# A change to a kernel

A Trainium2 kernel in raw Bass. Each change is traced through the code before it is run; then its result is given, and at the end why.

## The inputs

From the reference program:

~~~python
kernel_name = 'mk_sandwich_d1_jaxref_r8_0aab4e'
~~~

The reference program's inputs, by name, type and shape:

~~~text
L0_attn_input_states: float32 [4, 512, 512]
L0_attn_in_proj_w: float32 [18560, 512]
L0_attn_conv_w: float32 [10240, 1, 4]
L0_attn_conv_b: float32 [10240]
L0_attn_dt_bias: float32 [128]
L0_attn_A_log: float32 [128]
L0_attn_D: float32 [128]
L0_attn_norm_w: float32 [8192]
L0_attn_out_w: float32 [512, 8192]
L0_ffn_gate_w: float32 [8, 512]
L0_ffn_base_w: float32 [512, 512]
L0_ffn_base_b: float32 [512]
L0_ffn_lora_A: float32 [8, 16, 512]
L0_ffn_lora_B: float32 [8, 512, 16]
~~~

## The kernel

This version passes the check below. Parts that the changes do not touch are left out, as marked.

~~~python
from contextlib import ExitStack
import concourse.bass as bass
from concourse import mybir
F32 = mybir.dt.float32
F32R = mybir.dt.float32r
BF16 = mybir.dt.bfloat16
U32 = mybir.dt.uint32
ALU = mybir.AluOpType
ACT = mybir.ActivationFunctionType
P = 128
BATCH, SEQ, HID = 4, 512, 512
TOKENS = BATCH * SEQ
TILES = TOKENS // P
HEADS, HD, NS, GROUPS = 128, 64, 128, 8
HG = HEADS // GROUPS
HH = HG // 2
GW = HG * HD
HW = HH * HD
INTER = HEADS * HD
TAPS = 4
KT = HID // P
UT = 256
CU = UT // P
UNITS = TOKENS // UT
XC = GW // P
CT = XC + 2
GI = CU * 2
ITEMS = CT + GI
ORDER = [("tile", 0), ("tile", 1), ("tile", 2), ("tile", 3), ("tile", 4), ("gate", 0), ("tile", 5), ("tile", 6),
         ("gate", 1), ("tile", 7), ("tile", 8), ("tile", 9), ("gate", 2), ("gate", 3)]
AT_TILE = [ORDER.index(("tile", j)) for j in range(CT)]
AT_GATE = [ORDER.index(("gate", k)) for k in range(GI)]
NPRE = 4
STEPS = CU * 2
PAR = CT * (TAPS + 1) + XC
NARR = 5
WG = 2 * KT
PIECES = ([("c", j) for j in range(7)] + [("g", p) for p in range(WG)] + [("c", j) for j in range(7, CT)]
          + [("o", j) for j in range(XC)])
EPS = 1e-5
E, TOPK, RANK = 8, 2, 16
ER = E * RANK
SCALING = 32.0 / 16.0
DT, WDL, EC, CUM, DD = range(NARR)
def phase_inputs(nc, a, dr):
    with ExitStack() as ctx:
        def sb(name, shape, dt=F32):
            return ctx.enter_context(nc.sbuf_tensor(name, shape, dt))
        def pb(name):
            return ctx.enter_context(nc.psum_tensor(name, [P, 512], F32))
        def sem(name):
            return ctx.enter_context(nc.semaphore(name))
# ... lines 53 to 68 left out
        W = GROUPS * TILES * HG
# ... lines 70 to 110 left out
        NB = W // 512
        with nc.Block() as block:
            @block.sync
            def _(sp):
                sp.dma_start(wdt[:, :, :], a["wdt"]).then_inc(par_in, 16)
                for src, dst in ((a["dt_bias"], bias_b), (a["a_log"], alog_b), (a["d"], d_b)):
                    sp.dma_start(dst[:, :], src.partition_broadcast(P)).then_inc(par_in, 16)
                def load(t, i):
                    sp.dma_start(xin[:, i, :], x_v[bass.ds(t * P, P), :]).then_inc(x_in[i], 16)
                def store(n, i):
                    sp.wait_ge(lo_done, 2 * n + i + 1)
                    sp.dma_start(dr["xt"][bass.ds(n, 1), :, :, :, i * P:(i + 1) * P]
                                 .rearrange("o p l k t -> (o p) (l k) t"),
                                 xhl[:, i, :, :, :].rearrange("p l k t -> p (l k) t").bitcast(F32)).then_inc(xt_out[i], 16)
                load(0, 0)
                load(1, 1)
                with sp.Fori(0, TILES // 2 - 1) as n:
                    for i in range(2):
                        sp.wait_ge(normed, 2 * n + i + 1)
                        load(2 * n + 2 + i, i)
                        store(n, i)
                for i in range(2):
                    store(TILES // 2 - 1, i)
                sp.wait_ge(zeroed, 1)
                for t in range(TILES):
                    sp.dma_start(dr["acc"][t, :, :], zero[:, :]).then_inc(zero_out, 16)
                sp.wait_ge(v, 11 + 3)
                for g in range(GROUPS):
                    sp.dma_start(dr["tok"][g].rearrange("u p c a h -> p u (c a h)"),
                                 tok[:, g * TILES:(g + 1) * TILES, :, :]
                                 .rearrange("p (u c) a h -> p u (c a h)", c=CU)).then_inc(last_out, 16)
                sp.wait_ge(cum_t, NB + NB)
                for n in range(W // P):
                    sp.dma_start(dr["cum"][n * P:(n + 1) * P, :], cumT[:, n * P:(n + 1) * P]).then_inc(last_out, 16)
                sp.wait_ge(last_out, 16 * (GROUPS + W // P))
                sp.wait_ge(zero_out, 16 * TILES)
                sp.wait_ge(xt_out[0], 16 * (TILES // 2))
                sp.wait_ge(xt_out[1], 16 * (TILES // 2))
            @block.gpsimd
            def _(pool):
                pool.memset(zero[:, :], 0.0).then_inc(zeroed, 1)
                pool.memset(ident[:, :], 0.0).then_inc(consts, 1)
                pool.memset(incl[:, :], 1.0).then_inc(consts, 1)
                pool.memset(rest[:, :], 1.0).then_inc(consts, 1)
                pool.wait_ge(consts, 4)
                pool.affine_select(out=ident[:, :], in_=ident[:, :], compare_op=ALU.not_equal, fill=1.0,
                                   base=0, pattern=[[-1, P]], channel_multiplier=1).then_inc(consts, 1)
                pool.affine_select(out=incl[:, :], in_=incl[:, :], compare_op=ALU.is_ge, fill=0.0,
                                   base=0, pattern=[[1, P]], channel_multiplier=-1).then_inc(consts, 1)
                pool.affine_select(out=rest[:, :], in_=rest[:, :], compare_op=ALU.is_gt, fill=0.0,
                                   base=0, pattern=[[-1, P]], channel_multiplier=1).then_inc(consts, 1)
                with pool.Fori(0, TILES // 2) as n:
                    for i in range(2):
                        pool.wait_ge(stat, 4 * n + 2 * i + 2)
                        pool.tensor_tensor(rstd[:, i, :], mv[:, i, 1:2], eps_t[:, :], ALU.add).then_inc(var_eps, 1)
                        pool.wait_ge(var_eps, 2 * n + i + 1)
                        pool.tensor_tensor(rstd[:, i, :], rstd[:, i, :], mhalf[:, :], ALU.pow).then_inc(rstd_done, 1)
# ... lines 168 to 244 left out
            def _(act):
                with act.Fori(0, TILES // 2) as n:
                    for i in range(2):
                        act.wait_ge(turned, 2 * n + i + 1)
                        act.wait_ge(xt_out[i], 16 * n)
                        act.activation(xhl[:, i, 0, :, :].rearrange("p k t -> p (k t)"), pT[i][:, :],
                                       ACT.Copy).then_inc(hi_done, 1)
                act.wait_ge(v, 1)
                act.activation(e[:, :], e[:, :], ACT.Exp, scale=-1.0).then_inc(s, 1)
                act.wait_ge(v, 2)
                act.activation(ln[:, :], u[:, :], ACT.Ln).then_inc(s, 1)
                act.activation(a_b[:, :], alog_b[:, :], ACT.Exp).then_inc(s, 1)
                act.wait_ge(cum_t, NB)
                act.activation(tok[:, :, EC, :], cum[:, :].rearrange("p (n h) -> p n h", h=HG),
                               ACT.Exp).then_inc(s, 1)
                for n in range(NB):
                    act.wait_ge(cum_mm, NB)
                    last = act.activation(u[:, n * 512:(n + 1) * 512], pRn[n], ACT.Exp)
                last.then_inc(s, 1)
            @block.tensor
            def _(pe):
                pe.wait_ge(consts, 7)
                pe.wait_ge(par_in, 64)
                with pe.Fori(0, TILES // 2) as n:
                    for i in range(2):
                        pe.wait_ge(normed, 2 * n + i + 1)
                        for k in range(KT):
                            mm = pe.transpose(pT[i][:, k * P:(k + 1) * P], xn[:, i, k * P:(k + 1) * P], ident[:, :])
                        mm.then_inc(turned, 1)
                        pe.wait_ge(copied, 2 * n + i + 1)
                        for k in range(KT):
                            mm = pe.matmul(pD[i][:, 0:HEADS], xnT[:, i, k, :], wdt[:, k, :],
                                           start=(k == 0), stop=(k == KT - 1))
                        mm.then_inc(dt_mm, 1)
                pe.wait_ge(v, 12)
                pe.wait_ge(dt_raw, TILES)
                for n in range(NB):
                    part = slice(n * 512, (n + 1) * 512)
                    if n >= 2:
                        pe.wait_ge(cum_t, n - 1)
                    pe.matmul(pRn[n], rest[:, :], dA[:, part], start=True, stop=True)
                    pe.matmul(pC[n % 2][:, :], incl[:, :], dA[:, part], start=True, stop=True).then_inc(cum_mm, 1)
                pe.wait_ge(cum_t, NB)
                for n in range(NB):
                    if n >= 2:
                        pe.wait_ge(cum_t, NB + n - 1)
                    for j in range(512 // P):
                        c = n * 512 + j * P
                        mm = pe.transpose(pC[n % 2][:, j * P:(j + 1) * P], cum[:, c:c + P], ident[:, :])
                    mm.then_inc(cum_mm, 1)
def phase_mixer(nc, a, dr):
    with ExitStack() as ctx:
        def sb(name, shape, dt=F32):
            return ctx.enter_context(nc.sbuf_tensor(name, shape, dt))
        def pb(name):
            return ctx.enter_context(nc.psum_tensor(name, [P, 512], F32))
        def sem(name):
            return ctx.enter_context(nc.semaphore(name))
# ... lines 303 to 319 left out
        S = sb("S", [P, STEPS, HH, P])
# ... lines 321 to 323 left out
        xdt = sb("xdt", [P, HW])
# ... lines 325 to 339 left out
        pX, pI, pY, pS, pG, pO = (pb(n) for n in ("pX", "pI", "pY", "pS", "pG", "pO"))
# ... lines 341 to 353 left out
        def step_n(q, s, k):
            return 2 * STEPS * q + STEPS * s + k + 1
        def item_n(q, s, i):
            return 2 * ITEMS * q + ITEMS * s + i + 1
        def conv_n(q, s, j):
            return 2 * CT * q + CT * s + j + 1
        def pre_of(s, j):
            return (CT * s + j) % NPRE
        def chunk_n(q, s, c):
            return 2 * CU * q + CU * s + c + 1
        def unit_n(q, s):
            return 2 * q + s + 1
        def earlier(unit, k=0):
            return k > 0 or unit[1] == 1 or not isinstance(unit[0], int) or unit[0] > 0
        def has_inter(s, k):
            return not (s == 0 and k < 2)
        def has_state(s, k):
            return not (s == 1 and k >= 2)
        def inter_n(q, s, k):
            return 6 * q + STEPS * s + k - 1
        def state_n(q, s, k):
            return 6 * q + STEPS * s + k + 1
        def decay_n(q, s, k):
            return 4 * q + STEPS * s + k - 1
        def head_bc(t):
            return t.unsqueeze(2).broadcast_to([P, HH, HD])
        def by_head(t):
            return t.rearrange("p (h d) -> p h d", h=HH)
        def tok_of(s, k, arr):
            h = (k % 2) * HH
            return tok[:, s, k // 2, arr, h:h + HH]
        def slots(eng, body):
            body(None, (0, 0), 0, 0, False)
            with eng.Fori(0, GROUPS - 1) as g:
                with eng.Fori(0, BATCH - 1) as v:
                    q = g * BATCH + v
                    body((q, 0), (q, 1), g, v, False)
                    body((q, 1), (q + 1, 0), g, v, False)
                q = g * BATCH + BATCH - 1
                body((q, 0), (q, 1), g, BATCH - 1, True)
                body((q, 1), (q + 1, 0), g, BATCH - 1, True)
            g = GROUPS - 1
            with eng.Fori(0, BATCH - 1) as v:
                q = v + g * BATCH
                body((q, 0), (q, 1), g, v, False)
                body((q, 1), (q + 1, 0), g, v, False)
            q = GROUPS * BATCH - 1
            body((q, 0), (q, 1), g, BATCH - 1, False)
            body((q, 1), None, g, BATCH - 1, False)
        def raw_of(kind, j):
            return raw[:, PIECES.index((kind, j)) % 2, :]
        def raw_n(g, kind, j):
            return 16 * (len(PIECES) // 2 * g + PIECES.index((kind, j)) // 2 + 1)
        def wc_part(l, j):
            return Wc[:, l, j, :, :].rearrange("p k c -> p (k c)")
        def wg_part(l, p):
            half, k = divmod(p, KT)
            return Wg[:, l, k, half * HW:(half + 1) * HW]
        def norm_of(j):
            return par[:, CT * (TAPS + 1) + j:CT * (TAPS + 1) + j + 1]
        with nc.Block() as block:
            @block.sync
            def _(sp):
                split_of = {"c": (wc_lo, CT), "g": (wg_lo, WG), "o": (wo_lo, XC)}
                source = {"c": a["wc"], "g": a["wg"], "o": a["wo"]}
                def load_w(g, *which):
                    for n in which:
                        kind, j = PIECES[n]
                        many = split_of[kind][1]
                        if n >= 2 or not isinstance(g, int):
                            old_kind, old = PIECES[n - 2]
                            old_split, old_many = split_of[old_kind]
                            sp.wait_ge(old_split, old_many * (g if n >= 2 else g - 1) + old + 1)
                        sp.dma_start(raw[:, n % 2, :], source[kind][bass.ds(g * many + j, 1), :, :]
                                     .rearrange("o p n -> (o p) n")).then_inc(w_in[n % 2], 16)
                def load_xt(b, s):
                    sp.dma_start(xT[:, s, :, :, :].rearrange("p l k t -> p (l k t)").bitcast(F32),
                                 dr["xt"][bass.ds(2 * b + s, 1)].rearrange("o p l k t -> (o p) (l k t)")
                                 ).then_inc(xt_in[s], 16)
                def load_tok(g, b, s):
                    sp.dma_start(tok[:, s, :, :, :].rearrange("p c a h -> p (c a h)"),
                                 dr["tok_f"][bass.ds(g * UNITS + 2 * b + s, 1)]
                                 .rearrange("o p n -> (o p) n")).then_inc(tok_in[s], 16)
                def load_cum(g, b, s, k):
                    row = g * TILES * HG + (b * 4 + 2 * s + k // 2) * HG + (k % 2) * HH
                    sp.dma_start(S[:, k, :, :].rearrange("p h i -> p (h i)"),
                                 dr["cum"][bass.ds(row, HH), :].rearrange("h i -> (h i)")
                                 .partition_broadcast(P)).then_inc(cum_in[k], 16)
                def load_acc(w, v, c):
                    q, s = w
                    if earlier(w):
                        sp.wait_ge(acc_out[c], 32 * q + 16 * s)
                    sp.dma_start(acc[:, c, :], dr["acc"][bass.ds(4 * v + 2 * s + c, 1)]
                                 .rearrange("o p n -> (o p) n")).then_inc(acc_in[c], 16)
                def store_acc(w, v, c):
                    q, s = w
                    sp.wait_ge(acc_ok, chunk_n(q, s, c))
                    sp.dma_start(dr["acc"][bass.ds(4 * v + 2 * s + c, 1)].rearrange("o p n -> (o p) n"),
                                 acc[:, c, :]).then_inc(acc_out[c], 16)
                def body(w, u, g, v, reload):
                    if w is None:
                        sp.dma_start(params[:, :, :], a["params"]).then_inc(par_in, 16)
                        load_xt(0, 0)
                        load_tok(0, 0, 0)
                        load_w(0, 0, 1, 2)
                        load_xt(0, 1)
                        load_w(0, *range(3, len(PIECES)))
                        for k in range(STEPS):
                            load_cum(0, 0, 0, k)
                        return
                    q, s = w
                    has_next = not isinstance(v, int) or v < BATCH - 1
                    final = not has_next and not reload
                    if reload and s == 0:
                        load_w(g + 1, 0, 1)
                    ug, ub = (g, v) if s == 0 else (g, v + 1) if has_next else (g + 1, 0)
                    if u is not None and not final:
                        sp.wait_ge(item, item_n(u[0], u[1], -1))
                        load_xt(v + 1 if has_next else 0, s)
                    if u is not None:
                        if earlier(w):
                            sp.wait_ge(g_ok, step_n(q, s, -1))
                        load_tok(ug, ub, 1 - s)
                    for c in range(CU):
                        load_acc(w, v, c)
                    for k in range(STEPS):
                        if u is not None:
                            sp.wait_ge(intra, step_n(q, s, k))
                            load_cum(ug, ub, 1 - s, k)
                        if k == 3:
                            store_acc(w, v, 0)
                        if reload:
                            load_w(g + 1, *([(), (2, 3), (4, 5), (6, 7, 8)] if s == 0 else
                                            [(9, 10, 11, 12), (13, 14), (15, 16), (17, 18, 19)])[k])
                    if reload and s == 1:
                        load_w(g + 1, *range(20, len(PIECES)))
                    store_acc(w, v, 1)
                slots(sp, body)
                for c in range(CU):
                    sp.wait_ge(acc_out[c], 16 * GROUPS * TILES // 2)
            @block.tensor
            def _(pe):
                def project(u, i, g, fresh):
                    q, s = u
                    if i == 0:
                        pe.wait_ge(xt_in[s], 16 * q + 16)
                    kind, j = ORDER[i]
                    if fresh:
                        if kind == "tile":
                            pe.wait_ge(wc_lo, CT * g + j + 1)
                        else:
                            pe.wait_ge(wg_lo, WG * g + KT * (1 + j % 2))
                    if earlier(u, i // 2):
                        pe.wait_ge(taken, item_n(q, s, i - 2))
                    A = pA[i % 2]
                    n = 0
                    for k in range(KT):
                        for wl, xl in ((0, 0), (0, 1), (1, 0)):
                            if kind == "tile":
                                mm = pe.matmul(A[:, 0:UT], Wc[:, wl, j, k, :], xT[:, s, xl, k, :],
                                               start=(n == 0), stop=(n == 3 * KT - 1))
                            else:
                                half, c = j % 2, j // 2
                                mm = pe.matmul(A[:, :], xT[:, s, xl, k, c * P:(c + 1) * P],
                                               Wg[:, wl, k, half * HW:(half + 1) * HW],
                                               start=(n == 0), stop=(n == 3 * KT - 1))
                            n += 1
                    mm.then_inc(item, 1)
                def turn_x(w, k):
                    q, s = w
                    if k == 0:
                        pe.wait_ge(silued, conv_n(q, s, 5))
                    if k == 1:
                        pe.wait_ge(silued, conv_n(q, s, CT - 1))
                    if earlier(w, k):
                        pe.wait_ge(x_copied, step_n(q, s, k - 1))
                    for j in range(4):
                        mm = pe.transpose(pX[:, j * P:(j + 1) * P],
                                          hsT[:, s, (k % 2) * 4 + j, (k // 2) * P:(k // 2 + 1) * P], ident[:, :])
                    mm.then_inc(turned, 1)
                def score(w):
                    q, s = w
                    pe.wait_ge(silued, conv_n(q, s, 1))
                    if earlier(w):
                        pe.wait_ge(state_ok, state_n(q, s, -1) if s == 1 else 6 * q)
                    for c in range(CU):
                        part = slice(c * P, (c + 1) * P)
                        pe.matmul(pS[:, c * P:(c + 1) * P], bcT[:, s, 0, part], bcT[:, s, 1, part],
                                  start=True, stop=True)
                    for c in range(CU):
                        part = slice(c * P, (c + 1) * P)
                        mm = pe.transpose(pS[:, (CU + c) * P:(CU + c + 1) * P], bcT[:, s, 0, part], ident[:, :])
                    mm.then_inc(bg, 1)
                def scan(w, k):
                    q, s = w
                    pe.wait_ge(xdt_ok, step_n(q, s, k))
                    pe.wait_ge(s_ok, step_n(q, s, k))
                    if earlier(w, k):
                        pe.wait_ge(y_ok, step_n(q, s, k - 1))
                    for h in range(HH):
                        mm = pe.matmul(pY[:, h * HD:(h + 1) * HD], S[:, k, h, :], xdt[:, h * HD:(h + 1) * HD],
                                       start=True, stop=True)
                    mm.then_inc(intra, 1)
                    if has_inter(s, k):
                        pe.wait_ge(state_ok, state_n(q, s, k - 2))
                        half = (k % 2) * HW
                        pe.matmul(pI[:, :], bcT[:, s, 1, (k // 2) * P:(k // 2 + 1) * P],
                                  state[:, half:half + HW], start=True, stop=True).then_inc(inter, 1)
                    if has_state(s, k):
                        pe.wait_ge(xw_ok, state_n(q, s, k))
                        if k == 0:
                            pe.wait_ge(bgc, unit_n(q, s))
                        else:
                            pe.wait_ge(state_ok, state_n(q, s, k - 1))
                        pe.matmul(pS[:, :], Bt[:, k // 2, :], xw[:, :], start=True, stop=True).then_inc(states, 1)
                def turn_g(w, k):
                    q, s = w
                    pe.wait_ge(g_ok, step_n(q, s, k))
                    if earlier(w, k):
                        pe.wait_ge(g_lo, step_n(q, s, k - 1))
                    for j in range(4):
                        mm = pe.transpose(pG[:, j * P:(j + 1) * P], gg[:, j * P:(j + 1) * P], ident[:, :])
                    mm.then_inc(g_turned, 1)
                def output(w, g, k):
                    q, s = w
                    if s == 0 and k < 2:
                        pe.wait_ge(wo_lo, XC * g + 4 * k + 4)
                    if k % 2 == 0 and earlier(w, k):
                        pe.wait_ge(acc_ok, chunk_n(q, s, k // 2 - 1))
                    pe.wait_ge(g_lo, step_n(q, s, k))
                    n = 0
                    for j in range(4):
                        for gl, wl in ((0, 0), (0, 1), (1, 0)):
                            mm = pe.matmul(pO[:, :], gT[:, gl, j, :], Wo[:, wl, (k % 2) * 4 + j, :],
                                           start=(k % 2 == 0 and n == 0), stop=(k % 2 == 1 and n == 11))
                            n += 1
                    mm.then_inc(o_mm, 1)
                def body(w, u, g, v, reload):
                    fresh = u is not None and u[1] == 0 and (w is None or reload)
                    ug = g if w is None else g + 1
                    def items(*which):
                        if u is not None:
                            for i in which:
                                project(u, i, ug, fresh)
                    if w is None:
                        items(*range(ITEMS))
                        score(u)
                        turn_x(u, 0)
                        return
                    scan(w, 0)
                    turn_x(w, 1)
                    items(0, 1, 2, 3)
                    scan(w, 1)
                    turn_x(w, 2)
                    turn_g(w, 0)
                    items(4, 5)
                    output(w, g, 0)
                    scan(w, 2)
                    turn_x(w, 3)
                    turn_g(w, 1)
                    items(6, 7, 8)
                    output(w, g, 1)
                    scan(w, 3)
                    turn_g(w, 2)
                    items(9, 10)
                    output(w, g, 2)
                    items(11)
                    turn_g(w, 3)
                    if u is not None:
                        score(u)
                        turn_x(u, 0)
                    items(12)
                    output(w, g, 3)
                    items(13)
                pe.wait_ge(consts, 4)
                slots(pe, body)
            @block.scalar
            def _(act):
                def hi_c(g, j, used):
                    n = PIECES.index(("c", j)) % 2
                    act.wait_ge(w_in[n], raw_n(g, "c", j))
                    if used is not None:
                        act.wait_ge(item, used)
                    act.activation(wc_part(0, j), raw_of("c", j), ACT.Copy).then_inc(wc_hi, 1)
                def hi_g(g, p, used):
                    act.wait_ge(w_in[PIECES.index(("g", p)) % 2], raw_n(g, "g", p))
                    if used is not None:
                        act.wait_ge(item, used)
                    act.activation(wg_part(0, p), raw_of("g", p), ACT.Copy).then_inc(wg_hi, 1)
                def hi_o(g, j, used):
                    if j == 0:
                        act.wait_ge(par_ok, g + 1)
                    act.wait_ge(w_in[PIECES.index(("o", j)) % 2], raw_n(g, "o", j))
                    if used is not None:
                        act.wait_ge(o_mm, used)
                    act.activation(Wo[:, 0, j, :], raw_of("o", j), ACT.Copy, scale=norm_of(j)).then_inc(wo_hi, 1)
                def take(u, i):
                    q, s = u
                    kind, j = ORDER[i]
                    act.wait_ge(item, item_n(q, s, i))
                    if kind == "gate":
                        half, c = j % 2, j // 2
                        if earlier(u):
                            act.wait_ge(g_ok, step_n(q, s, 2 * c + half) - STEPS)
                        act.activation(sgate[:, c, half * HW:(half + 1) * HW], pA[i % 2][:, :],
                                       ACT.Silu).then_inc(taken, 1)
                        return
                    n = 2 * CT * q + CT * s + j
                    if earlier(u, j // NPRE):
                        act.wait_ge(conved, n + 1 - NPRE)
                    act.activation(pre[:, pre_of(s, j), TAPS - 1:], pA[i % 2][:, 0:UT], ACT.Copy).then_inc(taken, 1)
                def silu(u, j):
                    q, s = u
                    act.wait_ge(conved, conv_n(q, s, j))
                    out = bcT[:, s, j, :] if j < 2 else hsT[:, s, j - 2, :]
                    act.activation(out, conv[:, j % 2, :], ACT.Silu).then_inc(silued, 1)
                def copy_x(w, k):
                    q, s = w
                    act.wait_ge(turned, step_n(q, s, k))
                    if earlier(w, k):
                        act.wait_ge(xD_ok, step_n(q, s, k - 1))
                    act.activation(xtok[:, :], pX[:, :], ACT.Copy).then_inc(x_copied, 1)
                def relu(w, k):
# ... lines 677 to 679 left out
                    act.wait_ge(cum_in[k], 32 * q + 16 * s + 16)
                    if has_inter(s, k) and has_state(s, k):
                        act.activation(cdec[:, k, :], S[:, k, :, P - 1], ACT.Copy).then_inc(cum_last, 1)
                        act.wait_ge(cum_last, decay_n(q, s, k))
# ... lines 684 to 688 left out
                def decay(w, k):
                    q, s = w
                    act.wait_ge(relued, step_n(q, s, k))
                    if has_inter(s, k) and has_state(s, k):
                        act.activation(cdec[:, k, :], cdec[:, k, :], ACT.Exp).then_inc(cdec_ok, 1)
                    act.activation(S[:, k, :, :], S[:, k, :, :], ACT.Exp, scale=-1.0).then_inc(exped, 1)
                def square(w, k):
                    q, s = w
                    act.wait_ge(g_ok, step_n(q, s, k))
                    act.activation(sq[:, :], gg[:, :], ACT.Square, scale=GW ** -0.5,
                                   accum_out=ss[:, k:k + 1]).then_inc(squared, 1)
                def hi(w, k):
                    q, s = w
                    act.wait_ge(g_turned, step_n(q, s, k))
                    if earlier(w, k):
                        act.wait_ge(o_mm, step_n(q, s, k - 1))
                    act.activation(gT[:, 0, :, :].rearrange("p j t -> p (j t)"), pG[:, :],
                                   ACT.Copy).then_inc(g_hi, 1)
                def body(w, u, g, v, reload):
                    def proj(*which):
                        if u is not None:
                            for i in which:
                                take(u, i)
                    def act_on(*which):
                        if u is not None:
                            for j in which:
                                silu(u, j)
                    def new_c(slot, *which):
                        if reload and w[1] == slot:
                            for j in which:
                                hi_c(g + 1, j, item_n(w[0], 1, AT_TILE[j]))
                    def new_g(*which):
                        if reload and w[1] == 1:
                            for p in which:
                                hi_g(g + 1, p, item_n(w[0], 1, AT_GATE[2 + p // KT]))
                    def new_o(*which):
                        if reload and w[1] == 1:
                            for j in which:
                                hi_o(g + 1, j, step_n(w[0], 1, 2 + j // 4))
# ... lines 728 to 805 left out
            def _(dve):
                def lo_c(g, j):
                    dve.wait_ge(wc_hi, CT * g + j + 1)
                    dve.tensor_sub(wc_part(1, j), raw_of("c", j), wc_part(0, j).bitcast(F32)).then_inc(wc_lo, 1)
                def lo_o(g, j):
                    dve.wait_ge(wo_hi, XC * g + j + 1)
                    dve.scalar_tensor_tensor(out=Wo[:, 1, j, :], in0=raw_of("o", j), scalar=norm_of(j),
                                             in1=Wo[:, 0, j, :].bitcast(F32), op0=ALU.mult,
                                             op1=ALU.subtract).then_inc(wo_lo, 1)
                def convolve(u, j):
# ... lines 816 to 822 left out
                    dve.tensor_copy(pre[:, r, 0:TAPS - 1],
                                    zero3[:, :] if s == 0 else tails[:, j, :]).then_inc(pre_ok, 1)
                    dve.tensor_scalar(conv[:, b, :], pre[:, r, TAPS - 1:], tp(TAPS - 1), tp(TAPS),
                                      ALU.mult, ALU.add).then_inc(tap, 1)
# ... lines 827 to 837 left out
                def mask_scores(w):
                    q, s = w
                    dve.wait_ge(bg, unit_n(q, s))
                    dve.tensor_tensor(Gm[:, :, :], pS[:, 0:CU * P].rearrange("p (c i) -> p c i", c=CU),
                                      mask[:, :].unsqueeze(1).broadcast_to([P, CU, P]), ALU.mult)
                    dve.tensor_copy(Bt[:, :, :].rearrange("p c n -> p (c n)"),
                                    pS[:, CU * P:2 * CU * P]).then_inc(bgc, 1)
                def scores(w, k):
                    q, s = w
                    if k == 0:
                        dve.wait_ge(bgc, unit_n(q, s))
                    dve.wait_ge(exped, step_n(q, s, k))
                    dve.tensor_tensor(S[:, k, :, :], S[:, k, :, :],
                                      Gm[:, k // 2, :].unsqueeze(1).broadcast_to([P, HH, P]),
                                      ALU.mult).then_inc(s_ok, 1)
                def sums(w, k):
                    q, s = w
                    if earlier(w, k):
                        dve.wait_ge(g_ok, step_n(q, s, k - 1))
                    dve.wait_ge(xD_ok, step_n(q, s, k))
                    dve.wait_ge(intra, step_n(q, s, k))
                    ins = dve.tensor_tensor(ya[:, :], pY[:, :], xD[:, :], ALU.add)
                    if has_inter(s, k):
                        dve.wait_ge(inter, inter_n(q, s, k))
                        ins = dve.tensor_tensor(by_head(yb[:, :]), by_head(pI[:, :]),
                                                head_bc(tok_of(s, k, EC)), ALU.mult)
                    ins.then_inc(y_ok, 1)
                def update(w, k):
                    q, s = w
                    if not has_state(s, k):
                        return
                    half = slice((k % 2) * HW, (k % 2) * HW + HW)
                    dve.wait_ge(states, state_n(q, s, k))
                    if has_inter(s, k):
                        dve.wait_ge(decayed, decay_n(q, s, k))
                        dve.tensor_tensor(state[:, half], pS[:, :], state[:, half], ALU.add).then_inc(state_ok, 1)
                    else:
                        dve.tensor_copy(state[:, half], pS[:, :]).then_inc(state_ok, 1)
                def lo(w, k):
                    q, s = w
                    dve.wait_ge(g_hi, step_n(q, s, k))
                    dve.tensor_sub(gT[:, 1, :, :].rearrange("p j t -> p (j t)"), pG[:, :],
                                   gT[:, 0, :, :].rearrange("p j t -> p (j t)").bitcast(F32)).then_inc(g_lo, 1)
                def accumulate(w, c):
                    q, s = w
                    dve.wait_ge(o_mm, step_n(q, s, 2 * c + 1))
                    dve.wait_ge(r_ok, chunk_n(q, s, c))
                    dve.wait_ge(acc_in[c], 32 * q + 16 * s + 16)
                    dve.scalar_tensor_tensor(out=acc[:, c, :], in0=pO[:, :], scalar=rv[:, c:c + 1],
                                             in1=acc[:, c, :], op0=ALU.mult, op1=ALU.add).then_inc(acc_ok, 1)
                def body(w, u, g, v, reload):
                    def conv(*which):
                        if u is not None:
                            for j in which:
                                convolve(u, j)
                    def new_c(slot, *which):
                        if reload and w[1] == slot:
                            for j in which:
                                lo_c(g + 1, j)
                    def new_o(*which):
                        if reload and w[1] == 1:
                            for j in which:
                                lo_o(g + 1, j)
                    if w is None:
                        for j in range(5):
                            lo_c(0, j)
                            convolve(u, j)
                        for j in range(5, CT):
                            lo_c(0, j)
                        for j in range(XC):
                            lo_o(0, j)
                        for j in range(5, CT):
                            convolve(u, j)
                        mask_scores(u)
                        for k in range(STEPS):
                            scores(u, k)
                        return
                    if reload and w[1] == 1:
                        dve.tensor_copy(par[:, :], params[:, bass.ds(g + 1, 1), :]
                                        .rearrange("p o n -> p (o n)")).then_inc(par_ok, 1)
                        dve.wait_ge(par_ok, g + 2)
                    sums(w, 0)
                    conv(0)
                    update(w, 0)
                    conv(1, 2)
                    sums(w, 1)
                    lo(w, 0)
                    update(w, 1)
                    conv(3)
                    new_c(0, 0, 1)
                    conv(4)
                    sums(w, 2)
                    lo(w, 1)
                    update(w, 2)
                    conv(5)
                    new_c(0, 2, 3)
                    conv(6)
                    new_c(1, 7)
                    accumulate(w, 0)
                    sums(w, 3)
                    lo(w, 2)
                    update(w, 3)
                    new_c(1, 8, 9)
                    conv(7)
                    new_c(0, 4)
                    conv(8, 9)
                    lo(w, 3)
                    if u is not None:
                        mask_scores(u)
                    new_c(0, 5, 6)
                    if u is not None:
                        for k in range(STEPS):
                            scores(u, k)
                    new_o(0, 1, 2, 3)
                    accumulate(w, 1)
                    new_o(4, 5, 6, 7)
                dve.memset(zero3[:, :], 0.0)
                dve.memset(eps_t[:, :], EPS)
                dve.memset(mhalf[:, :], -0.5).then_inc(consts, 1)
                dve.wait_ge(par_in, 16)
                dve.tensor_copy(par[:, :], params[:, 0, :]).then_inc(par_ok, 1)
                dve.wait_ge(par_ok, 1)
                dve.wait_ge(consts, 4)
                slots(dve, body)
            @block.gpsimd
            def _(pool):
                def times(w, dst, k, arr):
                    return pool.tensor_tensor(by_head(dst[:, :]), by_head(xtok[:, :]),
                                              head_bc(tok_of(w[1], k, arr)), ALU.mult)
                def scale_x(w, k):
                    q, s = w
                    pool.wait_ge(x_copied, step_n(q, s, k))
                    if k == 0:
                        pool.wait_ge(tok_in[s], 16 * q + 16)
                    if earlier(w, k):
                        pool.wait_ge(intra, step_n(q, s, k - 1))
                    times(w, xdt, k, DT).then_inc(xdt_ok, 1)
                    if has_state(s, k):
                        if k > 0 or s == 1:
                            pool.wait_ge(states, state_n(q, s, k - 1))
                        elif earlier(w):
                            pool.wait_ge(states, 6 * q)
                        times(w, xw, k, WDL).then_inc(xw_ok, 1)
                    if earlier(w, k):
                        pool.wait_ge(y_ok, step_n(q, s, k - 1))
                    times(w, xD, k, DD).then_inc(xD_ok, 1)
                def gate(w, k):
                    q, s = w
                    pool.wait_ge(y_ok, step_n(q, s, k))
                    if has_inter(s, k):
                        pool.tensor_tensor(ya[:, :], ya[:, :], yb[:, :], ALU.add).then_inc(y_sum, 1)
                        pool.wait_ge(y_sum, inter_n(q, s, k))
                    if earlier(w, k):
                        pool.wait_ge(g_turned, step_n(q, s, k - 1))
                        pool.wait_ge(squared, step_n(q, s, k - 1))
# ... lines 993 to 996 left out
                def decay_state(w, k):
                    q, s = w
                    if not (has_inter(s, k) and has_state(s, k)):
                        return
                    half = slice((k % 2) * HW, (k % 2) * HW + HW)
                    pool.wait_ge(inter, inter_n(q, s, k))
                    pool.wait_ge(cdec_ok, decay_n(q, s, k))
                    pool.tensor_tensor(by_head(state[:, half]), by_head(state[:, half]),
                                       head_bc(cdec[:, k, :]), ALU.mult).then_inc(decayed, 1)
                def norm(w, c):
                    q, s = w
                    n = chunk_n(q, s, c - 1)
                    pool.wait_ge(squared, step_n(q, s, 2 * c + 1))
                    if earlier(w, c):
                        pool.wait_ge(acc_ok, n)
                    pool.tensor_tensor(rv[:, c:c + 1], ss[:, 2 * c:2 * c + 1], ss[:, 2 * c + 1:2 * c + 2],
                                       ALU.add).then_inc(ss_sum, 1)
                    pool.wait_ge(ss_sum, 2 * n + 1)
                    pool.tensor_tensor(rv[:, c:c + 1], rv[:, c:c + 1], eps_t[:, :], ALU.add).then_inc(ss_sum, 1)
                    pool.wait_ge(ss_sum, 2 * n + 2)
                    pool.tensor_tensor(rv[:, c:c + 1], rv[:, c:c + 1], mhalf[:, :], ALU.pow).then_inc(r_ok, 1)
                def lo_g(g, p):
                    pool.wait_ge(wg_hi, WG * g + p + 1)
                    pool.tensor_tensor(wg_part(1, p), raw_of("g", p), wg_part(0, p).bitcast(F32),
                                       ALU.subtract).then_inc(wg_lo, 1)
                def body(w, u, g, v, reload):
                    if w is None:
                        for p in range(WG):
                            lo_g(0, p)
                        scale_x(u, 0)
                        return
                    def new_g(*which):
                        if reload and w[1] == 1:
                            for p in which:
                                lo_g(g + 1, p)
                    new_g(0, 1)
                    for k in range(STEPS):
                        if k < STEPS - 1:
                            scale_x(w, k + 1)
                        if k == 0:
                            new_g(2, 3)
                        decay_state(w, k)
                        if k == 1:
                            new_g(4, 5)
                        gate(w, k)
                        if k == 1:
                            new_g(6, 7)
                        if k == 2:
                            norm(w, 0)
                    if u is not None:
                        scale_x(u, 0)
                    norm(w, 1)
# ... lines 1049 to 1056 left out
def phase_experts(nc, a, dr, out):
    with ExitStack() as ctx:
        def sb(name, shape, dt=F32):
            return ctx.enter_context(nc.sbuf_tensor(name, shape, dt))
        def pb(name):
            return ctx.enter_context(nc.psum_tensor(name, [P, 512], F32))
        def sem(name):
            return ctx.enter_context(nc.semaphore(name))
        NR = E + ER
# ... lines 1066 to 1074 left out
        NB = 4
# ... lines 1076 to 1105 left out
        with nc.Block() as block:
            @block.sync
            def _(sp):
                sp.dma_start(base[:, :, :], a["base"]).then_inc(par_in, 16)
                sp.dma_start(rl[:, :, :], a["rl"]).then_inc(par_in, 16)
                sp.dma_start(lb[:, :], a["lb"]).then_inc(par_in, 16)
                sp.dma_start(bias[:, :], a["base_b"].partition_broadcast(P)).then_inc(par_in, 16)
                def load(n, p):
                    for i in range(2):
                        t, j = 4 * n + 2 * p + i, 2 * p + i
                        sp.dma_start(y[:, j, :], dr["acc"][bass.ds(t, 1)]
                                     .rearrange("o p n -> (o p) n")).then_inc(pair_in[p], 16)
                        sp.dma_start(x[:, j, :], a["x"][bass.ds(t * P, P), :]).then_inc(pair_in[p], 16)
                def store(n, p):
                    for i in range(2):
                        t = 4 * n + 2 * p + i
                        sp.wait_ge(done, t + 1)
                        sp.dma_start(out[bass.ds(t * P, P), :], fo[:, i, :]).then_inc(pair_out[i], 16)
                load(0, 0)
                load(0, 1)
                with sp.Fori(0, TILES // NB - 1) as n:
                    for p in range(2):
                        store(n, p)
                        load(n + 1, p)
                for p in range(2):
                    store(TILES // NB - 1, p)
                for i in range(2):
                    sp.wait_ge(pair_out[i], 16 * (TILES // 2))
            @block.gpsimd
            def _(pool):
                pool.memset(ident[:, :], 0.0).then_inc(consts, 1)
                pool.memset(eidx[:, :], 0.0).then_inc(consts, 1)
                pool.wait_ge(consts, 3)
                pool.affine_select(out=ident[:, :], in_=ident[:, :], compare_op=ALU.not_equal, fill=1.0,
                                   base=0, pattern=[[-1, P]], channel_multiplier=1).then_inc(consts, 1)
                pool.iota(eidx[:, :], pattern=[[1, E]], base=0, channel_multiplier=0,
                          allow_small_or_imprecise_dtypes=True).then_inc(consts, 1)
                with pool.Fori(0, TILES // NB) as n:
                    for c in range(2 * 3 * 2):
                        which, i = (c // 2) % 3, c % 2
                        pool.wait_ge(var_ok, 12 * n + c + 1)
                        pool.tensor_tensor(rs[:, i, which:which + 1], mv[:, i, which, 1:2], eps_t[:, :],
                                           ALU.add).then_inc(rsum, 1)
                        pool.wait_ge(rsum, 12 * n + c + 1)
                        pool.tensor_tensor(rs[:, i, which:which + 1], rs[:, i, which:which + 1], mhalf[:, :],
                                           ALU.pow).then_inc(rstd_ok, 1)
            @block.scalar
            def _(act):
                with act.Fori(0, TILES // NB) as n:
                    for p in range(2):
                        for i in range(2):
                            act.wait_ge(turned, 4 * n + 2 * p + i + 1)
                            act.activation(xnT[:, i, :, :].rearrange("p k t -> p (k t)"), pT[i][:, :],
                                           ACT.Copy).then_inc(xT_ok, 1)
                        for i in range(2):
                            act.wait_ge(gap_ok, 4 * n + 2 * p + i + 1)
                            act.activation(ex[:, i, :], gap[:, i, :], ACT.Exp).then_inc(ex_ok, 1)
                        for i in range(2):
                            act.wait_ge(low_turned, 4 * n + 2 * p + i + 1)
                            act.activation(lowT[:, i, :], pL[i][0:ER, 0:P], ACT.Copy).then_inc(lowT_ok, 1)
            @block.tensor
            def _(pe):
                pe.wait_ge(consts, 5)
                pe.wait_ge(par_in, 64)
                with pe.Fori(0, TILES // NB) as n:
                    for p in range(2):
                        t0 = 4 * n + 2 * p
                        for i in range(2):
                            pe.wait_ge(xn_ok, t0 + i + 1)
                            for k in range(KT):
                                mm = pe.transpose(pT[i][:, k * P:(k + 1) * P], xn[:, i, k * P:(k + 1) * P],
                                                  ident[:, :])
                            mm.then_inc(turned, 1)
                        for i in range(2):
                            pe.wait_ge(xT_ok, t0 + i + 1)
                            for k in range(KT):
                                mm = pe.matmul(pR[i][:, 0:NR], xnT[:, i, k, :], rl[:, k, :],
                                               start=(k == 0), stop=(k == KT - 1))
                            mm.then_inc(routed, 1)
                        for i in range(2):
                            for k in range(KT):
                                pe.matmul(pF[i][:, :], xnT[:, i, k, :], base[:, k, :], start=(k == 0), stop=False)
                        for i in range(2):
                            pe.wait_ge(low_ok, t0 + i + 1)
                            pe.transpose(pL[i][0:ER, 0:P], low[:, i, :], ident[:, :]).then_inc(low_turned, 1)
                        for i in range(2):
                            pe.wait_ge(lowT_ok, t0 + i + 1)
                            pe.matmul(pF[i][:, :], lowT[:, i, :], lb[:, :], start=False, stop=True).then_inc(ffn, 1)
            @block.vector
            def _(dve):
# ... lines 1196 to 1199 left out
                PER_BODY = NB * 17
                with dve.Fori(0, TILES // NB) as n:
                    at = [0]
                    def step(ins):
                        ins.then_inc(v, 1)
                        at[0] += 1
                        dve.wait_ge(v, PER_BODY * n + at[0])
                    def variance(i, which, src):
                        step(dve.bn_stats(stats[:, i, :], src))
                        dve.memset(junk[:, :], 0.0)
                        dve.bn_aggr(mv[:, i, which, :], stats[:, i, :]).then_inc(var_ok, 1)
                    for p in range(2):
                        t0 = 4 * n + 2 * p
# ... lines 1213 to 1262 left out
def program(nc, a, out):
    dr = {
        "xt": nc.dram_tensor("scratch_xt", [UNITS, P, 2, KT, UT], F32).ap(),
        "tok": nc.dram_tensor("scratch_tok", [GROUPS, UNITS, P, CU, NARR, HG], F32).ap(),
        "cum": nc.dram_tensor("scratch_cum", [GROUPS * TILES * HG, P], F32).ap(),
        "acc": nc.dram_tensor("scratch_acc", [TILES, P, HID], F32).ap(),
    }
    dr["tok_f"] = dr["tok"].rearrange("g u p c a h -> (g u) p (c a h)")
    phase_inputs(nc, a, dr)
    phase_mixer(nc, a, dr)
    phase_experts(nc, a, dr, out)
def kernel(**inputs):
# ... lines 1275 to 1284 left out
    def channels(t):
        n = t.shape[-1]
        x, b, cc = (t[lo:hi].reshape(GROUPS, -1, P, n) for lo, hi in (
            (0, INTER), (INTER, INTER + GROUPS * NS), (INTER + GROUPS * NS, INTER + 2 * GROUPS * NS)))
        return _np.concatenate([b, cc, x], axis=1)
# ... lines 1290 to 1310 left out
    aps = {n: nc.dram_tensor("in_" + n, t.shape, _mybir.dt.from_np(t.dtype), kind="ExternalInput").ap()
           for n, t in arrays.items()}
    out = nc.dram_tensor("out", [TOKENS, HID], _mybir.dt.float32, kind="ExternalOutput").ap()
# ... lines 1314 to 1317 left out
~~~

## The check

Each version is built for the chip and then run in the instruction-level simulator with its race detector on. The run must end, and the outputs must be finite and agree with the reference within bounds. A version can fail by a data race, a semaphore race, a deadlock, NaN or inf, wrong values, a read of memory that it has not written, or a refusal by the build. The simulator fills memory that was never written with NaN and refuses most reads of bytes that still belong to an earlier tile. The race detector takes semaphore waits and drains, with what follows from them, as order. Queue order serves between TensorE's matmuls and transposes, except in the row-tile case below; on another engine it does not order a compute instruction's write after an earlier compute instruction's read, whatever the distance. It also counts as data races, when nothing orders them, two engines on one PSUM bank and 32-partition quadrant, reads included; two matmuls from different row tiles of one tiling mode into one bank and quadrant; and two Pool instructions in which different Q7 cores both read or both write the same 16 partitions, the cores being counted from each operand's start partition. A wait on an engine's compute instruction covers its earlier compute instructions. Most reads of SBUF or PSUM bytes last written under another tensor's name are refused, padding included.

## Change 1, to the kernel above

~~~diff
--- before.py
+++ after.py
@@ -493,7 +493,7 @@
                     sp.wait_ge(acc_out[c], 16 * GROUPS * TILES // 2)
             @block.tensor
             def _(pe):
-                def project(u, i, g, fresh):
+                def project(u, i, g, fresh, also=None):
                     q, s = u
                     if i == 0:
                         pe.wait_ge(xt_in[s], 16 * q + 16)
@@ -518,6 +518,8 @@
                                                Wg[:, wl, k, half * HW:(half + 1) * HW],
                                                start=(n == 0), stop=(n == 3 * KT - 1))
                             n += 1
+                            if also is not None and n > 3 * KT - HH:
+                                intra_head(*also, n - 3 * KT + HH - 1)
                     mm.then_inc(item, 1)
                 def turn_x(w, k):
                     q, s = w
@@ -544,16 +546,19 @@
                         part = slice(c * P, (c + 1) * P)
                         mm = pe.transpose(pS[:, (CU + c) * P:(CU + c + 1) * P], bcT[:, s, 0, part], ident[:, :])
                     mm.then_inc(bg, 1)
+                def intra_head(w, k, h):
+                    q, s = w
+                    if h == 0:
+                        pe.wait_ge(xdt_ok, step_n(q, s, k))
+                        pe.wait_ge(s_ok, step_n(q, s, k))
+                        if earlier(w, k):
+                            pe.wait_ge(y_ok, step_n(q, s, k - 1))
+                    mm = pe.matmul(pY[:, h * HD:(h + 1) * HD], S[:, k, h, :], xdt[:, h * HD:(h + 1) * HD],
+                                   start=True, stop=True)
+                    if h == HH - 1:
+                        mm.then_inc(intra, 1)
                 def scan(w, k):
                     q, s = w
-                    pe.wait_ge(xdt_ok, step_n(q, s, k))
-                    pe.wait_ge(s_ok, step_n(q, s, k))
-                    if earlier(w, k):
-                        pe.wait_ge(y_ok, step_n(q, s, k - 1))
-                    for h in range(HH):
-                        mm = pe.matmul(pY[:, h * HD:(h + 1) * HD], S[:, k, h, :], xdt[:, h * HD:(h + 1) * HD],
-                                       start=True, stop=True)
-                    mm.then_inc(intra, 1)
                     if has_inter(s, k):
                         pe.wait_ge(state_ok, state_n(q, s, k - 2))
                         half = (k % 2) * HW
@@ -587,22 +592,31 @@
                             mm = pe.matmul(pO[:, :], gT[:, gl, j, :], Wo[:, wl, (k % 2) * 4 + j, :],
                                            start=(k % 2 == 0 and n == 0), stop=(k % 2 == 1 and n == 11))
                             n += 1
+                            if k < STEPS - 2 and n > 12 - HH:
+                                intra_head(w, k + 2, n - 12 + HH - 1)
                     mm.then_inc(o_mm, 1)
                 def body(w, u, g, v, reload):
                     fresh = u is not None and u[1] == 0 and (w is None or reload)
                     ug = g if w is None else g + 1
-                    def items(*which):
+                    def items(*which, also=None):
                         if u is not None:
                             for i in which:
-                                project(u, i, ug, fresh)
+                                project(u, i, ug, fresh, also)
                     if w is None:
                         items(*range(ITEMS))
                         score(u)
                         turn_x(u, 0)
+                        for h in range(HH):
+                            intra_head(u, 0, h)
                         return
                     scan(w, 0)
                     turn_x(w, 1)
-                    items(0, 1, 2, 3)
+                    items(0, 1, 2)
+                    if u is not None:
+                        items(3, also=(w, 1))
+                    else:
+                        for h in range(HH):
+                            intra_head(w, 1, h)
                     scan(w, 1)
                     turn_x(w, 2)
                     turn_g(w, 0)
@@ -624,7 +638,7 @@
                         turn_x(u, 0)
                     items(12)
                     output(w, g, 3)
-                    items(13)
+                    items(13, also=(u, 0))
                 pe.wait_ge(consts, 4)
                 slots(pe, body)
             @block.scalar
~~~

### Trace

Step 1. Hunks in order.
- project gains `also`; from n = 5 it issues `intra_head` after each pA matmul (banks pA and pY, semaphores item and intra).
- `intra_head` takes from scan the three waits, the pY matmuls reading S and xdt, and the intra increment.
- scan keeps only the pI and pS parts.
- output interleaves step k+2's heads for k = 0, 1 (banks pO and pY).
- body: step 0 of the first unit after `turn_x(u, 0)`; step 1 inside item 3, or alone when u is None.
- The last hunk puts step 0 of the next unit inside item 13.

Step 2. Index arithmetic. HEADS/GROUPS = 16, so HH = 8, and KT = 4 gives 3*KT = 12. In project, n is raised before the test, so n = 5..12 gives h = n-12+8-1 = 0..7. Output uses the same numbers. All eight 64-column slices of pY are written once, and h = 7 increments intra. The `mm` inside `intra_head` is local, so `mm.then_inc(item, 1)` and `mm.then_inc(o_mm, 1)` still attach to the last pA or pO matmul.

Step 3. Does every step get exactly one intra? In the prologue (0,0) k=0 gives 1. Slot w=(0,0) gives k=1 in item 3 (value 2), k=2 in output 0 (3), k=3 in output 1 (4), then u=(0,1) k=0 in item 13 (5 = step_n(0,1,0)). A middle slot w=(q,1) gives 8q+6, 8q+7, 8q+8, then (q+1,0) gives 8q+9. In the last slot u is None: step 1 goes through the explicit loop, steps 2 and 3 through output, and `items(13, also=(u, 0))` does nothing. The count ends at step_n(31,1,3) = 256 with one increment per step, in order.

Step 4. Are the interleaved accumulation groups disturbed? The PSUM page says that a first matmul clears the written bits of its own bank and quadrants. pA, pO and pY are separate 2 KiB banks, so `start=True` on pY leaves the open pA or pO group alone. Within pY each head is a complete one-matmul group on its own columns. The operands span 128 partitions, so no differing row tiles arise.

Step 5. pY reuse. DVE reads pY in `sums(w, k)` and its last instruction increments y_ok. `intra_head` at h = 0 waits `y_ok, step_n(q, s, k - 1)`; for u k=0 that is step_n(w,3). `earlier` is false only for the first unit, k=0, where nothing has read pY. No bank conflict remains between DVE and PE.

Step 6. Did scan's other parts lean on the moved waits? pI was protected from the DVE read of the previous step by the y_ok wait. That wait still comes earlier on the PE queue: item 13 before `scan(u, 0)`, item 3 before `scan(w, 1)`, output 0 before `scan(w, 2)`. pS has its own waits (`xw_ok`, then `bgc` or `state_ok`). bcT is covered by the silued wait in score, issued before. Nothing lost.

Step 7. Did consumers of intra lean on older PE work that it used to follow? SP `load_cum` overwrites S[:, k] after intra(w,k), whose matmuls are the last readers and had waited s_ok. Pool overwrites xdt after intra of k-1. DVE lo of step k writes gT after g_hi, whose ACT producer waits o_mm. DVE reads pI after `inter`. mask_scores writes Gm after `bg`; score(u) follows the s_ok wait for (w,3), now inside output 1, so Gm's readers are finished. Weight halves are overwritten after item or o_mm. Each has its own semaphore.

Step 8. Can item 3 stall for ever? It waits s_ok(w,1), made in the previous slot; y_ok(w,0), from DVE's first `sums(w, 0)`, needing intra(w,0) and xD_ok(w,0), both from the previous slot; and xdt_ok(w,1). Pool's `scale_x(w, 1)` needs x_copied(w,1), from `turn_x(w, 1)` issued ahead of items 0 to 3. ACT's order of copy_x(w,1) against take(u,3) is in lines left out; the printed lines show no cycle.

Step 9. Output 0 waits y_ok(w,1) and xdt_ok(w,2). DVE reaches `sums(w, 1)` after conv 0, 1, 2 (items 0, 1, 2), all issued; inter(w,1) comes from `scan(w, 1)`. Pool's `scale_x(w, 2)` needs intra(w,1) and gate(w,0), neither needing o_mm(w,0). hi(w,1) and lo(w,1) need o_mm(w,0), but DVE reaches lo(w,1) after sums(w,2), which needs only intra(w,2), and PE does not wait for lo(w,1) here. No ring.

Step 10. Output 1 waits y_ok(w,2) and xdt_ok(w,3). y_ok(w,2) needs intra(w,2) and `scan(w, 2)`, both earlier, and conv(4), which is item 4. Pool's `scale_x(w, 3)` follows gate(w,1) and, on reload, new_g(4..7). Those raw pieces 11 to 14 are loaded by SP after intra(w,0) and intra(w,1). `accumulate(w, 0)`, needing o_mm(w,1), stands after sums(w,2), so DVE is not blocked first.

Step 11. Item 13 is the tightest. It waits s_ok(u,0), xdt_ok(u,0) and y_ok(w,3) before item 13 is signalled. DVE reaches `scores(u, 0)` after conv 9 (item 11), lo(w,3), mask_scores(u), and on reload new_c(5, 6), whose ACT halves wait for items 6 and 7. It does not need item 13 and precedes accumulate(w,1). Pool reaches `scale_x(u, 0)` before `norm(w, 1)`, after gate(w,3). cum for (u,0) is loaded after intra(w,0). Is exped(u,0) behind take(u,13) on ACT? That would close a ring. ACT's body order is in lines left out, so this stays open, but S[:, 0] for u is available from early in the slot, which allows an early decay.

Step 12. Data for the early step 0: S[:, 0] of u is final at s_ok(u,0) and xdt at xdt_ok(u,0). The next load into S[:, 0] waits intra(u,0). In the prologue the heads follow `turn_x(u, 0)`, where the old scan would have been next anyway.

Step 13. Weighing. Counts, banks, buffer reuse and carried waits hold. The riskiest new access is the read of S[:, 0] and xdt inside item 13 with the overwrite of pY, closed by the s_ok, xdt_ok and y_ok waits at h = 0. The remaining risk is a deadlock through ACT's unseen order around take 13 or take 3. The forecast is a pass.

Verdict before the run: it passes the check (chance of passing: 77 in 100).

### Result

The version passed the check.

## Why change 1 passed

A near version failed with a data race:

~~~text
PsumBankConflict: PSUM bank conflict (core 0): DVE READ(pI) and the earlier PE WRITE(pI) both use PSUM bank 3, partitions 0-31, and nothing orders them: the earlier instruction is PE instruction #509 and engine DVE is only synchronized with PE instructions through #508.
Prior Instruction I-1762 :  PE Matmult wait:S[state_ok]>=R[PE_tmp_1589] out=[dt.float32@pI_set:[[512, 128], [1, 512]]] in=[dt.float32@state_set+512:[[1024, 128], [1, 512]], dt.float32@bcT_set+384:[[1024, 128], [1, 128]]] start_tensor_calc=True stop_tensor_calc=True tile_size=(128, 128) tile_position=(0, 0)  update:S[inter]++1
[cut]
~~~

From that version to this one:

~~~diff
--- before.py
+++ after.py
@@ -593,6 +593,6 @@
                                            start=(k % 2 == 0 and n == 0), stop=(k % 2 == 1 and n == 11))
                             n += 1
-                            if k < STEPS - 1 and n > 12 - HH:
-                                intra_head(w, k + 1, n - 12 + HH - 1)
+                            if k < STEPS - 2 and n > 12 - HH:
+                                intra_head(w, k + 2, n - 12 + HH - 1)
                     mm.then_inc(o_mm, 1)
                 def body(w, u, g, v, reload):
@@ -612,5 +612,10 @@
                     scan(w, 0)
                     turn_x(w, 1)
-                    items(0, 1, 2, 3)
+                    items(0, 1, 2)
+                    if u is not None:
+                        items(3, also=(w, 1))
+                    else:
+                        for h in range(HH):
+                            intra_head(w, 1, h)
                     scan(w, 1)
                     turn_x(w, 2)
@@ -930,12 +935,12 @@
                     update(w, 0)
                     conv(1, 2)
+                    sums(w, 1)
                     lo(w, 0)
-                    sums(w, 1)
                     update(w, 1)
                     conv(3)
                     new_c(0, 0, 1)
                     conv(4)
+                    sums(w, 2)
                     lo(w, 1)
-                    sums(w, 2)
                     update(w, 2)
                     conv(5)
@@ -944,6 +949,6 @@
                     new_c(1, 7)
                     accumulate(w, 0)
+                    sums(w, 3)
                     lo(w, 2)
-                    sums(w, 3)
                     update(w, 3)
                     new_c(1, 8, 9)
~~~

It holds because `scan` lost its `y_ok` wait, yet still writes pI, the bank DVE reads in `sums` before incrementing `y_ok`. The wait now sits in `intra_head`, so those heads must be issued before the `scan` of the same step. They are: `items(3, also=(w, 1))` (or the explicit loop when `u` is None) before `scan(w, 1)`, `intra_head(w, k + 2, ...)` in outputs 0 and 1 before `scan(w, 2)` and `scan(w, 3)`, and item 13 (or the prologue loop) before the next `scan(w, 0)`.

The near version used `intra_head(w, k + 1, ...)`, so output 2 carried step 3 after `scan(w, 3)` was already queued. The latest `y_ok` wait ahead of that scan was for step 1. The message's matmul reads `state_set+512` and `bcT_set+384`, which is s = 0, k = 3, and it updates `inter`. The DVE read is likely step 2's, `by_head(pI[:, :])`, still unordered with it. The message supplies the rule: DVE and PE on one PSUM bank and partitions need order. The PSUM skill page agrees and calls such overlap a hardware error. The simulator pass settles nothing about the chip.

The trace in hindsight. The forecast was right. Step 6 decided it: the `y_ok` wait that protected pI still comes earlier on the PE queue. It leaves out output 1 before `scan(w, 3)`, the very place where the near version broke, though step 10 states that output 1 waits y_ok(w,2).

Step 9 is false in "which needs only intra(w,2)": `sums(w, 2)` also waits `g_ok` of step 1, `xD_ok` and, since `has_inter` holds for k = 2, `inter`. All three can still be met, so its conclusion stands.

Steps 8 and 11 rested on the left-out ACT body order. The pass settles both doubts: neither item 3 nor item 13 hangs in the simulator.

To carry over. When a wait is moved out of a function into interleaved code, list every bank the old wait also protected, here pI beside pY, and check that for each step the new wait is issued before the write left behind.
